# A change to a kernel

A Trainium2 kernel in raw Bass. Each change is traced through the code before it is run; then its result is given, and at the end why.

## The inputs

From the reference program:

~~~python
kernel_name = 'mk_gnn_ffn_d2_gnn_r32_798d24'
~~~

The reference program's inputs, by name, type and shape:

~~~text
x: float32 [3125, 256]
src: int32 [53125]
dst: int32 [53125]
edge_type_20: int32 [53125]
edge_weight1: float32 [53125, 1]
L0_gnn_weight: float32 [256, 256]
L0_gnn_bias: float32 [256]
L0_ffn_Wr: float32 [256, 8]
L0_ffn_br: float32 [8]
L0_ffn_W1: float32 [8, 256, 512]
L0_ffn_b1: float32 [8, 512]
L0_ffn_W2: float32 [8, 512, 256]
L0_ffn_b2: float32 [8, 256]
L0_ffn_gamma: float32 [256]
L0_ffn_beta: float32 [256]
L1_gnn_weight: float32 [20, 256, 256]
L1_ffn_W1: float32 [256, 1024]
L1_ffn_b1: float32 [1024]
L1_ffn_Wg: float32 [1024, 8]
L1_ffn_bg: float32 [8]
L1_ffn_Wd: float32 [8, 1024, 256]
L1_ffn_bd: float32 [8, 256]
~~~

## The kernel

This version passes the check below. Parts that the changes do not touch are left out, as marked.

~~~python
from contextlib import ExitStack
import concourse.bass as bass
from concourse import mybir
F32 = mybir.dt.float32
F32R = mybir.dt.float32r
I32 = mybir.dt.int32
ALU = mybir.AluOpType
ACT = mybir.ActivationFunctionType
AX = mybir.AxisListType
P = 128
N = 3125
D = 256
KD = D // P
NT = -(-N // P)
LAST = N - (NT - 1) * P
U = 5
IT = NT // U
NP = NT * P
E = 53125
CH = 4
GE = CH * P
NG = -(-E // GE)
ELAST = E - (NG - 1) * GE
RING = 4
R = 20
RP = R // 2
NE = 8
F0, F1 = 512, 1024
K0, K1 = F0 // P, F1 // P
NBLK = NG // 2
# ... lines 31 to 37 stand in the diff
ST = (N - NE) // P + NE
ZPARTS = 8
ZROWS = ST // ZPARTS
SC = 4
EPS = 1e-5
CAP = float(-(-N * 5 // (4 * NE)))
assert DENSE % 2 == 0 and DENSE * CH % PART == 0 and PART * NODES <= P and ST % ZPARTS == 0
assert NBLK % BATCH == 0 and NT == U * IT and NG % RING == 0 and ST % (2 * SC) == 0
def build(nc, x, src, dst, rel, ew, wg, bias, wr, br, w1, b1, w2, b2, gamma, beta,
          wrel, v1, c1, vg, cg, wd, bd, out):
    ctx = ExitStack()
    def sb(name, shape, dt=F32):
        return ctx.enter_context(nc.sbuf_tensor(name, shape, dt))
    def sem(name):
        return ctx.enter_context(nc.semaphore(name))
    passing = ExitStack()
    def passing_sem(name):
        passing_sems.append(passing.enter_context(nc.semaphore(name)))
        return passing_sems[-1]
# ... lines 57 to 59 left out
    def scratch(part):
        def run():
            with ExitStack() as own:
                part(lambda name, shape, dt=F32: own.enter_context(nc.sbuf_tensor(name, shape, dt)))
# ... lines 64 to 74 left out
    xn = sb("xn", [P, U, D])
# ... lines 76 to 78 left out
    before = sb("before", [P, P])
# ... lines 80 to 104 left out
    bank = [ctx.enter_context(nc.psum_tensor(f"bank{i}", [P, 512], F32)) for i in range(8)]
# ... lines 106 to 110 left out
    late = {}
# ... lines 112 to 165 left out
    def three_products(to, terms, before_term=None):
# ... lines 167 to 179 left out
    def front(own):
        raw, place = late["edges"], late["place"]
        weight = raw[:, 3, :].bitcast(F32)
        ef, column_i = own("ef", [P, 2, GE]), own("column_i", [P, GE], I32)
        node = late["node"]
        SRC, COLUMN = range(2)
        swap, lowest = own("swap", [P, NG]), own("lowest", [P, NG])
        lim_i, part_i, part = own("lim_i", [P, 2], I32), own("part_i", [P, 3], I32), own("part", [P, 3])
        w128 = own("w128", [P, 1])
        row_i, number_i = late["row_i"], own("number_i", [P, 1], I32)
        lim = own("lim", [P, 2])
        normal = own("p1_xn", [P, NT, D])
        PARTS = ((0, U), (U, 3 * U), (3 * U, NT))
        EVEN = (NG - 1) // 16 * 16
# ... lines 194 to 199 left out
        s_f, s_t, s_tab, s_ev = sem("edge_rows_ready"), sem("edges_transposed"), sem("spans_summed"), sem("edge_copies")
        s_bn, s_stat = sem("p1_bn_stats"), sem("p1_stat_step")
        s_xn, s_out = sem("p1_xn_ready"), sem("p1_rows_stored")
        with nc.Block() as block:
            @block.gpsimd
            def _(pool):
                nc.gpsimd.memset(ident[:, :], 0.0).then_inc(s_const, 1)
                pool.wait_ge(s_const, 1)
                nc.gpsimd.affine_select(out=ident[:, :], in_=ident[:, :], compare_op=ALU.not_equal, fill=1.0,
                                        base=0, pattern=[[-1, P]], channel_multiplier=1).then_inc(s_ident, 1)
                nc.gpsimd.memset(before[:, :], 1.0).then_inc(s_const, 1)
                nc.gpsimd.memset(ones[:, :], 1.0).then_inc(s_ident, 1)
                nc.gpsimd.iota(iota_i[:, :], pattern=[[1, P]], base=0, channel_multiplier=0).then_inc(s_ci, 1)
                nc.gpsimd.iota(base_i[:, :], pattern=[[P, NT]], base=0, channel_multiplier=0).then_inc(s_ci, 1)
                nc.gpsimd.iota(number_i[:, :], pattern=[[1, 1]], base=0, channel_multiplier=1).then_inc(s_ci, 1)
                pool.wait_ge(s_const, 2)
                nc.gpsimd.affine_select(out=before[:, :], in_=before[:, :], compare_op=ALU.is_gt, fill=0.0,
                                        base=0, pattern=[[1, P]], channel_multiplier=-1).then_inc(s_ident, 1)
                pool.wait_ge(s_ident, 3)
                nc.gpsimd.tensor_copy(valid[:, NT - 1:NT], before[:, LAST:LAST + 1]).then_inc(s_valid, 1)
# ... lines 220 to 226 stand in the diff
            @block.sync
            def _(sp):
                sp.wait_ge(s_pad, 4)
                for to, v in ((raw[:, 0, :], src), (raw[:, 1, :], rel), (raw[:, 2, :], dst),
                              (weight, ew.rearrange("e a -> (e a)"))):
                    for lo, hi in ((0, EVEN), (EVEN, NG - 1)):
                        sp.dma_start(to[lo:hi, :], v[lo * GE:hi * GE].rearrange("(g e) -> g e", e=GE))\
                            .then_inc(s_in, 16)
                    sp.dma_start(to[NG - 1:NG, 0:ELAST], v[(NG - 1) * GE:E].rearrange("(g e) -> g e", g=1))\
# ... lines 236 to 238 left out
                for c in range(IT - 1):
                    sp.wait_ge(s_xn, (c + 1) * U)
                    sp.dma_start(xn_d[c * U * P:(c + 1) * U * P, :].rearrange("(t p) d -> p t d", p=P),
                                 normal[:, c * U:(c + 1) * U, :]).then_inc(s_out, 16)
                sp.wait_ge(s_xn, NT - 1)
                sp.dma_start(xn_d[(NT - U) * P:(NT - 1) * P, :].rearrange("(t p) d -> p t d", p=P),
                             normal[:, NT - U:NT - 1, :]).then_inc(s_out, 16)
                sp.wait_ge(s_xn, NT)
                sp.dma_start(xn_d[(NT - 1) * P:N, :], normal[0:LAST, NT - 1, :]).then_inc(s_out, 16)
                sp.wait_ge(s_out, 16 * (IT + 1))
                sp.wait_ge(s_small, 32)
            @block.vector
            def _(dve):
# ... lines 252 to 271 left out
                for w in range(NT):
                    nc.vector.tensor_scalar(normal[:, w, :], x_all[:, w, :], mean[:, w:w + 1], rstd[:, w:w + 1],
                                            ALU.subtract, ALU.mult).then_inc(s_xn, 1)
# ... lines 275 to 281 left out
                nc.vector.tensor_reduce(lim[0:NG, 1:2], node[0:NG, :], AX.X, ALU.max).then_inc(s_f, 1)
# ... lines 283 to 333 left out
            def _(act):
                for i, (lo, hi) in enumerate(PARTS):
# ... lines 336 to 345 left out
                              allow_slow_non_contiguous=True).then_inc(s_later, 16)
                for tile, vec in ((gamma_s, gamma), (beta_s, beta), (cg_s, cg)):
                    act.dma_start(tile[:, :], vec.partition_broadcast(P)).then_inc(s_later, 16)
                act.wait_ge(s_in, 16 * 12)
# ... lines 350 to 355 stand in the diff
                act.wait_ge(s_later, 128)
    def first_sum():
        with ExitStack() as mine:
            def own(name, shape, dt=F32):
                return mine.enter_context(nc.sbuf_tensor(f"sum1_{name}", shape, dt))
            first_sum_program(own)
# ... lines 362 to 377 stand in the diff
        s_blank = passing_sem("sum1_last_rows_blank")
        BACKS = [range(t, min(t + TILES, NT)) for t in range(0, NT, TILES)]
        assert BACKS[-1] == range(NT - 1, NT)
        key, low = (shared[0:NG, RING * CH * D + i * GE:RING * CH * D + (i + 1) * GE].bitcast(I32) for i in range(2))
# ... lines 382 to 388 stand in the diff
        mask, off, at = own("mask", [P, PART]), own("off", [P, PART]), own("at", [P, 1])
        lim4 = own("lim4", [P, 2, CH])[0:DENSE]
# ... lines 391 to 399 stand in the diff
        s_got = [sem(f"sum1_rows_gathered{s}") for s in range(RING)]
        s_hot, s_sumT, s_turn = passing_sem("sum1_onehot_ready"), passing_sem("sum1_summed"), passing_sem("sum1_sum_copied")
        s_prod, s_acc, s_used = passing_sem("sum1_product"), passing_sem("sum1_added"), passing_sem("sum1_block_used")
        s_hot2, s_sumT2, s_turn2 = passing_sem("sum1_further_onehot"), passing_sem("sum1_further_summed"), passing_sem("sum1_further_copied")
        s_prod2, s_acc2 = passing_sem("sum1_further_product"), passing_sem("sum1_further_added")
# ... lines 405 to 411 stand in the diff
        s_opart, s_osum, s_oT = passing_sem("sum1_own_product"), passing_sem("sum1_own_sum_added"), passing_sem("sum1_own_turned")
        s_oturn, s_oprod, s_oacc = passing_sem("sum1_own_turned_copied"), passing_sem("sum1_own_times_wg"), passing_sem("sum1_own_added")
        acc = x_all
        def column(of, m):
            return of[:, m % CH, m // CH:m // CH + 1]
        def columns_of(d, of):
            return [column(of, m) for m in range(d * PART, (d + 1) * PART)]
        BESIDE = HALVES - 2
        def counted(k):
            return range(COLUMNS * k // BESIDE, COLUMNS * (k + 1) // BESIDE) if k < BESIDE else range(0)
        whole = [next(k for k in range(BESIDE) if (d + 1) * PART - 1 in counted(k)) for d in range(UNITS_D)]
        FIRST_STEPS = NT // 2
        def begun(k):
            return [d for d in range(UNITS_D) if whole[d] == k]
# ... lines 426 to 435 left out
        def sumT(b):
            return bank[b][:, 0:D].rearrange("p (k n) -> p k n", k=KD)
        with nc.Block() as block:
            @block.sync
            def _(sp):
                for c, tiles in enumerate(BACKS):
                    if c >= 2:
                        sp.wait_ge(s_rest, c - 1)
                    if tiles[-1] < NT - 1:
                        sp.dma_start(back[c % 2][:, 0:len(tiles), :], xn_d[tiles[0] * P:(tiles[-1] + 1) * P, :]
                                     .rearrange("(t p) d -> p t d", p=P)).then_inc(s_back[c % 2], 16)
                    else:
                        sp.wait_ge(s_blank, 1)
                        sp.dma_start(back[c % 2][0:LAST, 0, :], xn_d[(NT - 1) * P:N, :]).then_inc(s_back[c % 2], 16)
                empty_sorted(sp, s_tokens)
            @block.scalar
            def _(act):
                def keep_counts(m):
                    d, c = divmod(m, PART)
# ... lines 455 to 457 left out
                    nc.scalar.copy(counts[:, d % 2, :, c, :], bank[6 + m % 2][:, 0:KEYS]
                                   .rearrange("p (t n) -> p t n", t=NT)).then_inc(s_kept, 1)
                def turn(u):
                    act.wait_ge(s_sumT, u + 1)
                    nc.scalar.copy(turned[:, u % 2, :, :], sumT(u % 2)).then_inc(s_turn, 1)
                def keep_sums(d):
                    act.wait_ge(s_parts, d + 1)
# ... lines 465 to 473 stand in the diff
                            keep_counts(m)
                    turn(unit_of(k))
                    if k == 0:
                        for m in counted(k):
# ... lines 478 to 483 left out
            def _(pool):
                for n in range(NG - DENSE):
                    if n >= RING:
                        k = n // 2 - RING // 2
                        pool.wait_ge(s_sumT, unit_of(k) + 1)
                        pool.wait_ge(s_used, k + 1)
                    for j in range(CH):
# ... lines 491 to 493 left out
                        ).then_inc(s_got[n % RING], 16)
            @block.vector
            def _(dve):
                nodes = iota_row[:, None, :].to_broadcast([P, CH, P])
                link = Chain(dve, s_prep)
                def first_onehot(k):
                    if k >= 2:
                        dve.wait_ge(s_sumT, unit_of(k - 2) + 1)
# ... lines 502 to 507 left out
                def column_onehots(m):
                    if m >= DHOTS:
                        dve.wait_ge(s_count, m - DHOTS + 1)
# ... lines 511 to 513 left out
                def partial_onehot(d):
                    if d > 0:
                        dve.wait_ge(s_sumT, unit_of_dense(d - 1) + 1)
# ... lines 517 to 525 left out
                def further_windows(k):
# ... lines 527 to 529 left out
                    with dve.If(further > 0):
# ... lines 531 to 533 left out
                        with dve.Fori(0, further) as i:
# ... lines 535 to 547 left out
                            nc.vector.tensor_copy(turned[:, 2, :, :], sumT(5)).then_inc(s_turn2, 1)
# ... lines 549 to 567 left out
                def finish_dense(d):
                    u = unit_of_dense(d)
                    w = dve.value_load(spans_d[0:1, 0, d:d + 1], min_val=0, max_val=NT - 1)
                    tiles = dve.value_load(spans_d[0:1, 1, d:d + 1], min_val=0, max_val=NT)
                    finish(u, dense_masks, d, w)
                    with dve.If(tiles > 0):
                        before_u = dve.value_load(spans_d[0:1, 2, d:d + 1], min_val=0, max_val=UNITS_D * NT)
                        dve.wait_ge(s_acc, u + 1)
                        with dve.Fori(0, tiles) as i:
# ... lines 577 to 584 left out
                            with dve.Fori(0, NT) as t:
# ... lines 586 to 591 left out
                                for c, of in enumerate(columns_of(d, row_f)):
                                    pair = onehot[:, FURTHER_SET, c % 2, 0:2, :]
                                    if c >= 2:
                                        dve.wait_ge(s_ocount, (n * NT + t) * PART + c - 1)
# ... lines 596 to 599 left out
                                dve.wait_ge(s_ocount, (n * NT + t) * PART + PART)
# ... lines 601 to 605 left out
                            nc.vector.tensor_copy(turned[:, 2, :, :], sumT(5)).then_inc(s_oturn, 1)
# ... lines 607 to 625 left out
                    nc.vector.tensor_copy(wide[:, :], late["wide_i"][:, :])
                    link(nc.vector.tensor_copy(off[:, :], late["off_i"][:, :]))
# ... lines 628 to 680 left out
                def places():
                    dve.wait_ge(s_wide, 1)
                    lowest = bank[7][:, 0:COLUMNS]
                    w128, low_from, low_before = (bank[7][:, COLUMNS + i * UNITS_D:COLUMNS + (i + 1) * UNITS_D]
                                                  for i in range(3))
                    link(nc.vector.tensor_tensor(key_f[:, :, :], key_f[:, :, :],
                                                 lowest.rearrange("p (g j) -> p j g", j=CH), ALU.subtract))
                    nc.vector.tensor_scalar(from_d[:, :], low_from, number[:, :], None, ALU.is_le)
                    nc.vector.tensor_scalar(before_d[:, :], low_before, number[:, :], None, ALU.is_gt)
                    link(nc.vector.tensor_tensor(v_all[:, :, :], lowest.rearrange("p (d c) -> p d c", c=PART),
                                                 mask[:, None, :].to_broadcast([P, UNITS_D, PART]), ALU.mult))
# ... lines 692 to 694 left out
                    link(nc.vector.tensor_copy(v_i[:, :], v_f[:, NODE, :]))
                    link(nc.vector.tensor_scalar(v_i[:, :], v_i[:, :], P - 1, None, ALU.bitwise_and))
                    link(nc.vector.tensor_copy(v_f[:, COLUMN, :], v_i[:, :]))
                    nc.vector.tensor_tensor(v_f[:, BASE, :], v_f[:, NODE, :], w128, ALU.subtract)
# ... lines 699 to 708 stand in the diff
                            dve.wait_ge(s_rest, c + 1)
                            nc.vector.memset(back[c % 2][:, 0, :], 0.0).then_inc(s_blank, 1)
                by_key = Chain(dve, s_key)
                def edge(i):
                    return late["edges"][0:NG, i, :]
                def word(i):
                    return late["keys"][0:NG, i * GE:(i + 1) * GE]
                def pack(n):
                    SRC, REL, DST, EW = range(4)
                    if n == 0:
                        by_key(nc.vector.tensor_scalar(key, edge(REL), 1.0, None, ALU.add))
                        by_key(nc.vector.tensor_scalar(key, key, PLACE_BITS, None, ALU.logical_shift_left))
                        by_key(nc.vector.tensor_tensor(key, key, late["place"][0:NG, :], ALU.bitwise_or))
# ... lines 722 to 740 left out
                def add_bias(c):
                    dve.wait_ge(s_acc, unit_of(BIAS_AT + c))
                    part = acc[:, c * U:(c + 1) * U, :]
                    nc.vector.tensor_tensor(part, part, late["bias_s"][:, None, :].to_broadcast([P, U, D]), ALU.add)\
                        .then_inc(s_bias, 1)
                    dve.wait_ge(s_bias, c + 1)
                def new_tokens(i):
                    dve.wait_ge(s_zero, 16 * i)
                    nc.vector.tensor_scalar(token_column(), late["row_i"][:, i * ZROWS:(i + 1) * ZROWS], float(NP), None,
                                            ALU.add).then_inc(s_tokens, 1)
                TOKENS_AT, BIAS_AT, PACK_AT = 4, 13, 18
# ... lines 752 to 766 stand in the diff
                    for d in closed(k):
                        partial_onehot(d)
                    if TOKENS_AT < k < TOKENS_AT + ZPARTS:
                        new_tokens(k - TOKENS_AT)
                    if BIAS_AT <= k < BIAS_AT + IT:
# ... lines 772 to 776 left out
                        finish_dense(d)
            @block.tensor
            def _(pe):
                def count(m):
# ... lines 781 to 801 stand in the diff
                    for half in range(KD):
                        last = nc.tensor.matmul(to, turned[:, slot, half, :], late["wg_s"][:, half, :],
                                                start=(half == 0), stop=(half == KD - 1))
                    return last
                def multiply(d, t):
                    if t == 0:
                        pe.wait_ge(s_kept, (d + 1) * PART)
                        if d > 0:
                            pe.wait_ge(s_sums, d)
                    if d == 0 and t % TILES == 0:
                        pe.wait_ge(s_rest, t // TILES + 1)
                    of = counts[:, d % 2, t, :, :].rearrange("p c n -> p (c n)")
                    to = bank[4][0:VIRTUAL, 0:D]
                    nc.tensor.matmul(to, of, xn_h[:, t, :], start=(t == 0), stop=False, skip_group_check=True)
                    last = nc.tensor.matmul(to, of, xn_l[:, t, :], start=False, stop=(t == NT - 1),
# ... lines 817 to 819 left out
                def sum_parts(d):
# ... lines 821 to 827 left out
                    last.then_inc(s_sumT, 1)
# ... lines 829 to 833 left out
                def again(d):
                    tiles = pe.value_load(spans_d[0:1, 1, d:d + 1], min_val=0, max_val=NT)
                    with pe.If(tiles > 0):
                        before_u = pe.value_load(spans_d[0:1, 2, d:d + 1], min_val=0, max_val=UNITS_D * NT)
                        with pe.Fori(0, tiles) as i:
                            n = before_u + i
                            with pe.Fori(0, NT) as t:
                                for c in range(PART):
                                    pe.wait_ge(s_ohot, (n * NT + t) * PART + c + 1)
                                    pair = onehot[:, FURTHER_SET, c % 2, 0:2, :]
                                    nc.tensor.matmul(bank[5][:, 0:P], pair[:, 0, :], pair[:, 1, :], start=(c == 0),
                                                     stop=(c == PART - 1)).then_inc(s_ocount, 1)
                                pe.wait_ge(s_okept, n * NT + t + 1)
                                nc.tensor.matmul(bank[5][:, D:2 * D], own_counts[:, :],
                                                 xn_h[:, ds(t, 1), :].rearrange("p a d -> p (a d)").bitcast(F32),
                                                 start=True, stop=False)
                                nc.tensor.matmul(bank[5][:, D:2 * D], own_counts[:, :],
                                                 xn_l[:, ds(t, 1), :].rearrange("p a d -> p (a d)").bitcast(F32),
                                                 start=False, stop=True).then_inc(s_opart, 1)
                            pe.wait_ge(s_osum, (n + 1) * (NT + 1))
                            for half in range(KD):
                                last = nc.tensor.matmul(sumT(5)[:, half, :], own_sum[:, half * P:(half + 1) * P],
                                                        ident[:, :], start=True, stop=True)
                            last.then_inc(s_oT, 1)
                            pe.wait_ge(s_oturn, n + 1)
                            times_wg(2, bank[5][:, D:2 * D]).then_inc(s_oprod, 1)
                        pe.nop()
                    pe.nop()
                def sum_block(k, between):
                    u, g = unit_of(k), DENSE + 2 * k
                    further = pe.value_load(spans[0:1, 2, g:g + 1], min_val=0, max_val=NT - 1)
                    pe.wait_ge(s_hot, k + 1)
                    if u >= 2:
                        pe.wait_ge(s_turn, u - 1)
                    sum_rows(k % 2, k, sumT(u % 2), between).then_inc(s_sumT, 1)
                    with pe.If(further > 0):
                        pe.wait_ge(s_hot, max(k + 1, 2))
                        before_k = pe.value_load(before_i[0:1, g:g + 1], min_val=0, max_val=NG * NT)
                        with pe.Fori(0, further) as i:
                            n = before_k + i + 1
                            pe.wait_ge(s_hot2, n)
                            sum_rows(FURTHER_SET, k, sumT(5), ()).then_inc(s_sumT2, 1)
                            pe.wait_ge(s_turn2, n)
                            times_wg(2, bank[5][:, D:2 * D]).then_inc(s_prod2, 1)
                        pe.nop()
                    pe.nop().then_inc(s_used, 1)
                pe.wait_ge(s_lim, 1)
                for q in range(2):
                    for j in range(CH):
                        last = nc.tensor.matmul(bank[6][0:1, (q * CH + j) * DENSE:(q * CH + j + 1) * DENSE],
                                                lim4[:, q, j:j + 1], ident[0:DENSE, 0:DENSE], start=True, stop=True)
                last.then_inc(s_ends, 1)
                pe.wait_ge(s_row, 1)
                nc.tensor.matmul(bank[7][:, 0:COLUMNS + 3 * UNITS_D], ones[0:1, :], wide_row[:, :], start=True, stop=True)\
                    .then_inc(s_wide, 1)
                for k in range(HALVES):
                    sum_block(k, counted(k) if k > 0 else ())
                    if k == 0:
                        for m in counted(k):
                            count(m)
                    for d in dense_at(k):
                        sum_parts(d)
                    for d in closed(k):
                        for t in range(FIRST_STEPS, NT):
                            multiply(d, t)
                    for d in begun(k):
                        for t in range(FIRST_STEPS):
# ... lines 901 to 905 left out
    def second_sum():
        with ExitStack() as mine:
            def own(name, shape, dt=F32):
                return mine.enter_context(nc.sbuf_tensor(f"sum3_{name}", shape, dt))
            second_sum_program(own)
    def second_sum_program(own):
# ... lines 912 to 915 left out
        EARLY_SLOTS, LATE_SLOTS = 2, 3
# ... lines 917 to 919 left out
        s_got = [sem(f"sum3_rows_gathered{s}") for s in range(LATE_SLOTS)]
        s_back = [sem(f"sum3_early_back{s}") for s in range(EARLY_SLOTS)]
# ... lines 922 to 929 left out
        with nc.Block() as block:
            @block.sync
            def _(sp):
                for h in range(NBLK):
# ... lines 934 to 936 left out
                    sp.dma_start(early_ring[:, h % EARLY_SLOTS], early_rows[h // BATCH, h % BATCH])\
                        .then_inc(s_back[h % EARLY_SLOTS], 16)
# ... lines 939 to 943 left out
            def _(pool):
                for h in range(NBLK):
# ... lines 946 to 948 left out
                    for k in range(LATE):
# ... lines 950 to 952 left out
                        ).then_inc(s_got[h % LATE_SLOTS], 16)
# ... lines 954 to 996 left out
            def _(pe):
                def product(slot, h, b, first):
                    for k in range(CLASSES):
                        if first and k == 0:
                            pe.wait_ge(s_back[h % EARLY_SLOTS], 16 * (h // EARLY_SLOTS + 1))
                        if first and k == EARLY:
                            pe.wait_ge(s_got[h % LATE_SLOTS], 16 * LATE * (h // LATE_SLOTS + 1))
# ... lines 1004 to 1020 left out
    def transposed_norm():
        xTh, xTl = late["xTh"], late["xTl"]
        full = shared[:, 0:U * D].rearrange("p (u k n) -> p u k n", u=U, k=KD)
        s_xn, s_T = sem("ln2_xn_ready"), sem("ln2_transposed")
        s_xT, s_xTl = sem("ln2_head_ready"), sem("ln2_rest_ready")
        with nc.Block() as block:
# ... lines 1027 to 1031 left out
            def _(dve):
                row_stats(dve, "ln2")
                def one_pass(it, first):
                    for u in range(U):
# ... lines 1036 to 1038 left out
                        normalise(xn[:, u, :], x_all, w).then_inc(s_xn, 1)
# ... lines 1040 to 1051 left out
            def _(pe):
                def one_pass(it, first, last_pass):
                    for u in range(U):
                        w = it * U + u
                        pe.wait_ge(s_xn, w + 1)
# ... lines 1057 to 1066 left out
            def _(act):
                def one_pass(it, first):
                    for u in range(U):
# ... lines 1070 to 1073 left out
                        turned = tslot(u).rearrange("p (k n) -> p k n", k=KD)
                        nc.scalar.copy(full[:, u, :, :], turned)
                        nc.scalar.copy(xTh[:, :, ds(w * P, P)], turned).then_inc(s_xT, 1)
# ... lines 1077 to 1084 left out
    def routing(own):
# ... lines 1086 to 1097 left out
        with nc.Block() as block:
# ... lines 1099 to 1155 left out
            def _(act):
# ... lines 1157 to 1162 left out
                for i in range(2):
                    nc.scalar.copy(w1_h[:, i, :, :], w1_raw[:, i, :, :]).then_inc(s_w1h, 1)
# ... lines 1165 to 1197 left out
    def top2_ffn(own):
# ... lines 1199 to 1216 left out
        SLICE = GE // CLASSES
# ... lines 1218 to 1224 left out
        with nc.Block() as block:
# ... lines 1226 to 1272 left out
            def _(act):
# ... lines 1274 to 1285 left out
                for a, to in enumerate((srcrel_i, dst_s, ew_s)):
                    act.wait_ge(s_edgeT, a + 1)
                    for q in range(2):
                        for z in range(2):
                            part = slice(z * SLICE, (z + 1) * SLICE)
# ... lines 1291 to 1294 left out
            def _(dve):
# ... lines 1296 to 1302 left out
                def compare(n):
# ... lines 1304 to 1306 left out
                    if block < RUN:
                        def half(ap, up, h):
# ... lines 1309 to 1314 left out
                    else:
                        def half(ap, h):
# ... lines 1317 to 1385 left out
    def relational_table(own):
        xTh, xTl = late["xTh"], late["xTl"]
        STAGES, BANKS, SLOTS = 5, 5, 5
# ... lines 1389 to 1393 left out
        s_xn, s_T, s_xTh, s_xT = sem("p3_xn_ready"), sem("p3_transposed"), sem("p3_xT_head"), sem("p3_xT_ready")
# ... lines 1395 to 1398 left out
        s_got = [sem(f"p3_early_gathered{i}") for i in range(SLOTS)]
# ... lines 1400 to 1405 left out
        def turned(w):
# ... lines 1407 to 1413 left out
        with nc.Block() as block:
            @block.sync
            def _(sp):
                for b in range(EARLY * NB):
                    i = b % SLOTS
                    sp.wait_ge(s_got[i], 16 * BATCH * (b // SLOTS + 1))
# ... lines 1420 to 1423 left out
            def _(pool):
                for b in range(EARLY * NB):
# ... lines 1426 to 1431 left out
                    for n in range(BATCH):
# ... lines 1433 to 1435 left out
                        ).then_inc(s_got[i], 16)
            @block.tensor
            def _(pe):
                def transpose_tile(w):
                    pe.wait_ge(s_xn, w + 1)
# ... lines 1441 to 1446 left out
                def one_pass(it, first):
                    for m in range(ROUND):
# ... lines 1449 to 1457 left out
                        part = slice(w * P, (w + 1) * P)
# ... lines 1459 to 1467 left out
            def _(act):
# ... lines 1469 to 1473 left out
                def store(it, m):
# ... lines 1475 to 1477 left out
                    act.dma_start(rel_d[w * P:w * P + n, ds((it * 2 + h) * (2 * D), 2 * D)],
                                  stage[0:n, m % STAGES, :].bitcast(I32)).then_inc(s_out[m % STAGES], 16)
# ... lines 1480 to 1483 left out
                def head_of_tile(w):
                    act.wait_ge(s_T, w + 1)
                    nc.scalar.copy(xTh[:, :, w * P:(w + 1) * P], by_feature(turned(w))).then_inc(s_xTh, 1)
                def heads_of_weights(i, turn):
                    act.wait_ge(s_raw[i], 16 * KD * (turn + 1))
                    nc.scalar.copy(wh[:, i, :, :], weights(i)).then_inc(s_wh, 1)
                def one_pass(it, first, last_load, last_heads):
                    for m in range(ROUND):
# ... lines 1492 to 1494 left out
                        if m % 2 == 0:
# ... lines 1496 to 1498 left out
                            nc.scalar.copy(stage[:, m % STAGES, :], bank[m % BANKS][:, :]).then_inc(s_copied[0], 1)
# ... lines 1500 to 1522 left out
            def _(dve):
                def normalise_tile(w):
                    if w >= U:
                        dve.wait_ge(s_T, w - U + 1)
                    normalise(xn[:, w % U, :], x_all, w).then_inc(s_xn, 1)
                def rest(w):
                    dve.wait_ge(s_xTh, w + 1)
                    part = slice(w * P, (w + 1) * P)
# ... lines 1531 to 1566 left out
    def choose_logits(own):
# ... lines 1568 to 1581 left out
        s_step, s_xn, s_T = sem("p4_step"), sem("p4_xn_ready"), sem("p4_transposed")
# ... lines 1583 to 1588 left out
        def turned(u, first):
# ... lines 1590 to 1594 left out
        with nc.Block() as block:
# ... lines 1596 to 1604 left out
            def _(pe):
                def transpose_tile(c, u, first):
                    w = c * U + u
                    pe.wait_ge(s_xn, w + 1)
# ... lines 1609 to 1664 left out
            def _(act):
                def head_of_tile(c, u, first=False):
                    w = c * U + u
                    act.wait_ge(s_T, w + 1)
                    nc.scalar.copy(xTh[:, :, columns(c, u * P, P)], by_feature(turned(u, first))).then_inc(s_xTh, 1)
                def copy_logits(c, h, first):
# ... lines 1671 to 1673 left out
                    nc.scalar.copy(lT[:, h * HALF:(h + 1) * HALF], bank[4 + h][0:2 * NE, 0:HALF]).then_inc(s_lT, 1)
# ... lines 1675 to 1689 left out
                nc.scalar.copy(v1_h[:, :, :], late["v1_raw"]).then_inc(s_wh, 1)
# ... lines 1691 to 1700 left out
            def _(dve):
# ... lines 1702 to 1714 left out
                def normalise_tile(c, u, first):
                    if not first:
                        dve.wait_ge(s_T, (c - 1) * U + u + 1)
                    nc.vector.tensor_scalar(xn[:, u, :], x_all[:, ds(c * U + u, 1), :]
                                            .rearrange("p a d -> p (a d)"), mv[:, u:u + 1], rs[:, u:u + 1],
                                            ALU.subtract, ALU.mult).then_inc(s_xn, 1)
# ... lines 1721 to 1781 left out
    def dispatch(own):
# ... lines 1783 to 1789 left out
        base = own("ds_base", [P, NE])
# ... lines 1791 to 1794 left out
        s_xn, s_put = sem("ds_xn_ready"), [sem(f"ds_scattered{u}") for u in range(U)]
# ... lines 1796 to 1798 left out
        with nc.Block() as block:
            @block.vector
            def _(dve):
# ... lines 1802 to 1856 left out
                for w in range(NT):
# ... lines 1858 to 1861 left out
                    nc.vector.tensor_scalar(rows[:, u, 0:D], x_all[:, w, :], mean[:, w:w + 1], rstd[:, w:w + 1],
                                            ALU.subtract, ALU.mult).then_inc(s_xn, 1)
# ... lines 1864 to 1874 left out
            def _(pool):
                pool.wait_ge(s_pos, 1)
                for w in range(NT):
                    n = P if w < NT - 1 else LAST
                    pool.wait_ge(s_xn, w + 1)
# ... lines 1880 to 1882 left out
                for u in range(U):
                    pool.wait_ge(s_put[u], 16 * IT)
    @scratch
    def sorted_experts(own):
# ... lines 1887 to 1900 left out
        with nc.Block() as block:
# ... lines 1902 to 1973 left out
            def _(dve):
                def split(c, i, first, second=False):
# ... lines 1976 to 1978 left out
                    for u in range(SC):
# ... lines 1980 to 1985 left out
                        part = slice(u * P, (u + 1) * P)
                        nc.vector.tensor_copy(xTh[:, i, :, part], rows).then_inc(s_xTh, 1)
# ... lines 1988 to 2023 left out
    def combine(own):
        y = own("cb_rows", [P, NT, D])
        s_in, s_add, s_out = [sem(f"cb_rows_loaded{c}") for c in range(IT)], sem("cb_added"), sem("cb_stored")
        with nc.Block() as block:
            @block.scalar
            def _(act):
# ... lines 2030 to 2033 left out
                act.dma_start(y[0:LAST, NT - 1, :], y_d[(NT - 1) * P:N, :]).then_inc(s_in[IT - 1], 16)
            @block.vector
            def _(dve):
                for w in range(NT):
                    c = w // U
                    n = P if w < NT - 1 else LAST
                    if w % U == 0:
                        dve.wait_ge(s_in[c], 16 if c < IT - 1 else 32)
# ... lines 2042 to 2045 left out
            def _(sp):
# ... lines 2047 to 2054 left out
                sp.wait_ge(s_out, 16 * (IT + 1))
# ... lines 2056 to 2064 left out
    live, count = [], [0]
    def allocate(*buffers):
        def run():
            live.append(ExitStack())
            for name, shape, dt in buffers:
                count[0] += 1
                late[name] = live[-1].enter_context(nc.sbuf_tensor(f"{name}_{count[0]}", shape, dt))
        return run
    def release():
        live.pop().close()
    late["v1_raw"] = shared[:, 0:KD * F1].rearrange("p (k n) -> p k n", k=KD)
    transposed = (("xTh", [P, KD, NP], F32R), ("xTl", [P, KD, NP], F32R))
    parts = [
# ... lines 2078 to 2085 stand in the diff
        transposed_norm, passing.close,
        allocate(("w1_h", [P, 2, KD, F0], F32R), ("w1_l", [P, 2, KD, F0], F32R), ("b1_s", [P, 2, K0], F32), ("b2c", [P, D], F32)),
        routing, top2_ffn,
        release,
# ... lines 2090 to 2102 left out
        for part in parts:
# ... lines 2104 to 2121 left out
~~~

## The check

Each version is built for the chip and then run in the instruction-level simulator with its race detector on. The run must end, and the outputs must be finite and agree with the reference within bounds. A version can fail by a data race, a semaphore race, a deadlock, NaN or inf, wrong values, a read of memory that it has not written, or a refusal by the build. The simulator fills memory that was never written with NaN and refuses most reads of bytes that still belong to an earlier tile.

## Change 1, to the kernel above

~~~diff
--- before.py
+++ after.py
@@ -31,7 +31,7 @@
 CLASSES, EARLY = 8, 4
 BATCH = 4
 NB = NBLK // BATCH
-DENSE, PART, NODES = 40, 10, 12
+DENSE, PART, NODES = 44, 11, 11
 RUN = 64
 WORDS, PLACE_BITS, LOW = 3, 6, 20
 COMPARES = [(block, block >> d) for block in (2, 4, 8, 16, 32, 64) for d in range(1, block.bit_length())]
@@ -220,7 +220,7 @@
                 nc.gpsimd.memset(valid[:, 0:NT - 1], 1.0)
                 nc.gpsimd.memset(late["zeros"][:, :], 0.0).then_inc(s_z, 1)
                 nc.gpsimd.iota(row_i[:, :], pattern=[[1, ST]], base=0, channel_multiplier=ST).then_inc(s_z, 1)
-                nc.gpsimd.iota(late["wide_i"][:, :], pattern=[[1, NT * NODES]], base=0, channel_multiplier=0)
+                nc.gpsimd.iota(late["wide_i"][:, :], pattern=[[1, NT * NODES + NT * NODES % 2]], base=0, channel_multiplier=0)
                 nc.gpsimd.iota(late["off_i"][:, :], pattern=[[-NODES, PART]], base=0, channel_multiplier=1)
                 nc.gpsimd.iota(place[:, :].rearrange("p (b e) -> p b e", e=RUN), pattern=[[0, GE // RUN], [1, RUN]],
                                base=0, channel_multiplier=0)
@@ -350,6 +350,11 @@
                 for to, m in ((ef[0:NG, SRC, :], 0), (node[0:NG, :], 2)):
                     nc.scalar.copy(to, raw[0:NG, m, :]).then_inc(s_cast, 1)
                 for n, (to, groups) in enumerate(((src_i, NG), (late["node_T"], DENSE), (dst_rel, NG))):
+                    if n == 2:
+                        for c in range(IT):
+                            act.wait_ge(s_xn, (c + 1) * U)
+                            part = slice(c * U, (c + 1) * U)
+                            nc.scalar.copy(late["xn_h"][:, part, :], normal[:, part, :]).then_inc(s_ev, 1)
                     act.wait_ge(s_t, n + 1)
                     nc.scalar.copy(to[:, :, :], bank[n][:, 0:CH * groups].rearrange("p (j g) -> p j g", j=CH))\
                         .then_inc(s_ev, 1)
@@ -362,16 +367,16 @@
     def first_sum_program(own):
         HALVES, COLUMNS = (NG - DENSE) // 2, DENSE * CH
         UNITS_D, KEYS, VIRTUAL = COLUMNS // PART, NT * NODES, PART * NODES
+        EVEN = KEYS + KEYS % 2
         SETS, DHOTS = 3, 10
         FURTHER_SET, BCH = SETS - 1, 2 * CH
         onehot = own("onehot", [P, SETS, 2, CH, P])
         turned = own("turned", [P, 3, KD, P])
-        hot_row, hot_key = own("hot_row", [P, DHOTS, P], F32R), own("hot_key", [P, DHOTS, KEYS], F32R)
+        hot_row, hot_key = own("hot_row", [P, DHOTS, P], F32R), own("hot_key", [P, DHOTS, EVEN], F32R)
         counts = own("counts", [P, 2, NT, PART, NODES], F32R)
         spare = xn[:, :, :].rearrange("p u d -> p (u d)")
         sums_s, own_sum, hot_sum, own_counts = spare[:, 0:D], spare[:, D:2 * D], spare[:, 2 * D:2 * D + P], spare[:, 2 * D + P:3 * D]
-        xn_h = own("xn_h", [P, NT, D], F32R)
-        xn_l = own("xn_l", [P, NT, D], F32R)
+        xn_h, xn_l = late["xn_h"], own("xn_l", [P, NT, D], F32R)
         TILES = 4
         back = [shared[:, RING * CH * D:].rearrange("p (t d) -> p t d", d=D), xn[:, 0:TILES, :]]
         s_back = [passing_sem(f"sum1_rows_back{i}") for i in range(2)]
@@ -382,7 +387,7 @@
         srcrel_flat, dst_flat, ew_flat = (of[:, :, :].rearrange("p a b -> p (a b)") for of in (srcrel_i, dst_s, ew_s))
         part_i, key_f, row_f, tile_f = (of[:, at:at + COLUMNS].rearrange("p (j g) -> p j g", j=CH) for of, at in (
             (srcrel_flat, NG + 3 * UNITS_D), (dst_flat, 2 * PART), (ew_flat, 0), (ew_flat, COLUMNS)))
-        node_f, wide = late["node_T"], own("wide", [P, KEYS])
+        node_f, wide = late["node_T"], own("wide", [P, EVEN])
         dst_v, from_d, before_d = own("dst_v", [P, UNITS_D]), own("from_d", [P, UNITS_D]), own("before_d", [P, UNITS_D])
         v_f, v_i = own("v_f", [P, 4, UNITS_D]), own("v_i", [P, UNITS_D], I32)
         v_all = own("v_all", [P, UNITS_D, PART])
@@ -391,9 +396,10 @@
         first_use = onehot[0:1, FURTHER_SET].rearrange("p z j n -> p (z j n)")
         ends = first_use[:, 0:3 * COLUMNS].rearrange("p (i n) -> p i n", i=3)
         unit = first_use[:, 3 * COLUMNS:3 * COLUMNS + 10 * UNITS_D].rearrange("p (i n) -> p i n", i=10)
-        unit_i = first_use[:, 640:640 + 3 * UNITS_D].rearrange("p (i n) -> p i n", i=3).bitcast(I32)
-        wide_row = first_use[:, 688:688 + COLUMNS + 3 * UNITS_D]
-        before_f = first_use[:, 896:896 + NG]
+        used = 3 * COLUMNS + 10 * UNITS_D
+        unit_i = first_use[:, used:used + 3 * UNITS_D].rearrange("p (i n) -> p i n", i=3).bitcast(I32)
+        wide_row = first_use[:, used + 3 * UNITS_D:used + 6 * UNITS_D + COLUMNS]
+        before_f = own_sum[0:1, 0:NG]
         spans_d = srcrel_flat[0:1, 0:3 * UNITS_D].rearrange("p (i n) -> p i n", i=3)
         before_i = srcrel_flat[0:1, 3 * UNITS_D:3 * UNITS_D + NG]
         own_dst, own_tile = dst_flat[:, 0:PART], dst_flat[:, PART:2 * PART]
@@ -405,7 +411,7 @@
         s_key, s_tokens, s_bias = passing_sem("sum1_key_step"), passing_sem("sum1_tokens_written"), passing_sem("sum1_bias_added")
         s_prep, s_lim, s_ends = passing_sem("sum1_column_step"), passing_sem("sum1_column_limits"), passing_sem("sum1_limits_turned")
         s_row, s_wide = passing_sem("sum1_limits_row"), passing_sem("sum1_limits_everywhere")
-        s_head, s_rest = passing_sem("sum1_row_heads"), passing_sem("sum1_row_rests")
+        s_rest = passing_sem("sum1_row_rests")
         s_dhot, s_count, s_kept = passing_sem("sum1_column_onehots"), passing_sem("sum1_column_counted"), passing_sem("sum1_counts_copied")
         s_parts, s_sums, s_mhot = passing_sem("sum1_partial_sums"), passing_sem("sum1_partial_sums_copied"), passing_sem("sum1_partial_onehot")
         s_ohot, s_ocount, s_okept = passing_sem("sum1_own_onehots"), passing_sem("sum1_own_counted"), passing_sem("sum1_own_counts_copied")
@@ -465,9 +471,6 @@
                     if d > 0:
                         act.wait_ge(s_sumT, unit_of_dense(d - 1) + 1)
                     nc.scalar.copy(sums_s[0:VIRTUAL, :], bank[4][0:VIRTUAL, 0:D]).then_inc(s_sums, 1)
-                for c, tiles in enumerate(BACKS):
-                    act.wait_ge(s_back[c % 2], 16 * (c // 2 + 1))
-                    nc.scalar.copy(xn_h[:, tiles[0]:tiles[-1] + 1, :], back[c % 2][:, 0:len(tiles), :]).then_inc(s_head, 1)
                 for k in range(HALVES):
                     if k > 0:
                         for m in counted(k):
@@ -699,10 +702,11 @@
                     link(nc.vector.tensor_tensor(v_f[:, SHIFT, :], v_f[:, COLUMN, :], low_before, ALU.is_lt))
                     link(nc.vector.scalar_tensor_tensor(out=dst_v[:, :], in0=v_f[:, SHIFT, :], scalar=-float(P),
                                                         in1=v_f[:, BASE, :], op0=ALU.mult, op1=ALU.add))
-                def row_rests():
-                    for c, tiles in enumerate(BACKS):
+                def row_rests(*parts):
+                    for c in parts:
+                        tiles = BACKS[c]
                         part = slice(tiles[0], tiles[-1] + 1)
-                        dve.wait_ge(s_head, c + 1)
+                        dve.wait_ge(s_back[c % 2], 16 * (c // 2 + 1))
                         nc.vector.tensor_tensor(xn_l[:, part, :], back[c % 2][:, 0:len(tiles), :],
                                                 xn_h[:, part, :].bitcast(F32), ALU.subtract).then_inc(s_rest, 1)
                         if c == len(BACKS) - 3:
@@ -752,15 +756,19 @@
                 limits()
                 first_onehot(0)
                 sources()
+                row_rests(0)
                 unit_limits()
+                row_rests(1)
                 first_onehot(1)
                 places()
                 for m in counted(0):
                     column_onehots(m)
-                row_rests()
+                row_rests(2)
                 for k in range(HALVES):
                     for m in counted(k + 1):
                         column_onehots(m)
+                    if k < 2:
+                        row_rests(3 + 2 * k, 4 + 2 * k)
                     if 0 < k < HALVES - 1:
                         first_onehot(k + 1)
                     further_windows(k)
@@ -781,21 +789,21 @@
                     pe.wait_ge(s_dhot, m + 1)
                     if m >= 2:
                         pe.wait_ge(s_kept, m - 1)
-                    nc.tensor.matmul(bank[6 + m % 2][:, 0:KEYS], hot_row[:, m % DHOTS, :], hot_key[:, m % DHOTS, :],
+                    nc.tensor.matmul(bank[6 + m % 2][:, 0:EVEN], hot_row[:, m % DHOTS, :], hot_key[:, m % DHOTS, :],
                                      start=True, stop=True).then_inc(s_count, 1)
                 def sum_rows(slot, k, to, between):
                     between = list(between)
-                    for half in range(KD):
-                        for n in range(BCH):
-                            z, j = divmod(n, CH)
-                            place = 2 * k + z
-                            if slot != FURTHER_SET and half == 0 and j == 0:
-                                pe.wait_ge(s_got[place % RING], (place // RING + 1) * (16 * CH))
+                    for n in range(BCH):
+                        z, j = divmod(n, CH)
+                        place = 2 * k + z
+                        if slot != FURTHER_SET and j == 0:
+                            pe.wait_ge(s_got[place % RING], (place // RING + 1) * (16 * CH))
+                        for half in range(KD):
                             last = nc.tensor.matmul(to[:, half, :], ring[:, place % RING, j, half * P:(half + 1) * P],
                                                     onehot[:, slot, z, j, :], start=(n == 0), stop=(n == BCH - 1),
                                                     skip_group_check=True)
-                            if n % 2 and between:
-                                count(between.pop(0))
+                        if between and n < BCH - 1:
+                            count(between.pop(0))
                     assert not between
                     return last
                 def times_wg(slot, to):
@@ -2078,8 +2086,8 @@
         allocate(("keys", [P, 4 * GE], I32)),
         allocate(("zeros", [P, ZROWS * (D + 1)], F32), ("edges", [P, 4, GE], I32), ("place", [P, GE], I32),
                  ("wg_s", [P, KD, D], F32), ("bias_s", [P, D], F32),
-                 ("node", [P, GE], F32), ("node_T", [P, CH, DENSE], F32), ("row_i", [P, ST], I32),
-                 ("wide_i", [P, NT * NODES], I32), ("off_i", [P, PART], I32)),
+                 ("xn_h", [P, NT, D], F32R), ("node", [P, GE], F32), ("node_T", [P, CH, DENSE], F32), ("row_i", [P, ST], I32),
+                 ("wide_i", [P, NT * NODES + NT * NODES % 2], I32), ("off_i", [P, PART], I32)),
         front, first_sum,
         release,
         allocate(*transposed),
~~~

### Trace

1. Hunks in order.
 - Constants: DENSE, PART, NODES go from 40, 10, 12 to 44, 11, 11.
 - `wide_i` iota: width padded to an even number.
 - Front, scalar engine: five copies from `normal` into `late["xn_h"]`, placed before the third transposed copy. Each increments `s_ev`.
 - First sum: `EVEN` pads `hot_key` and `wide`. `xn_h` comes from `late`.
 - The views `unit_i` and `wide_row` move inside `first_use`. `before_f` moves to `own_sum[0:1, 0:NG]`.
 - `s_head` and the scalar copies of heads are removed.
 - `row_rests` takes parts and waits on `s_back`. Its calls are spread out.
 - `count` uses EVEN columns. `sum_rows` swaps its two loops.
 - The allocation gains `xn_h` and a padded `wide_i`.

2. Constants. NG = ceil(53125/512) = 104, and 44 is even. 44·4 = 176 is divisible by 11, giving UNITS_D = 16. PART·NODES = 121 ≤ 128. HALVES = (104−44)/2 = 30 and BESIDE = 28. KEYS = 275 and EVEN = 276, so one count output takes 1104 bytes, inside a 2 KiB bank. The asserts hold. NG − DENSE = 60 gathered blocks, which is 2·30.

3. Counts placed beside a block. `counted(k)` spans 176k/28 to 176(k+1)/28, so 6 or 7 columns. k = 0 gives 0..5 (6). k = 1 gives 6..11 (6). k = 27 gives 169..175 (7). The new `sum_rows` pops once for each n < 7, which is 7 at most, so `assert not between` holds. For k = 28 and 29 the list is empty.

4. The pad column of `hot_key`. `wide` is converted from `wide_i` in full width (`wide[:, :]`, `late["wide_i"][:, :]`), and both are 276 wide. The compare that writes `hot_key` is in left-out lines 511 to 513, so its width is not shown. `keep_counts` reads only `0:KEYS`, so the pad product is not used.

5. Front copies. Does `act.wait_ge(s_xn, (c + 1) * U)` complete? The vector loop `for w in range(NT)` increments `s_xn` 25 times, and the waits are 5, 10, ..., 25. Whether those increments depend on the third `s_ev` copy lies in left-out lines 252 to 271. The printed text shows only a `lim` reduce after the loop. `s_ev` now reaches 2, then 7, then 8. No printed line waits for it; a wait for 3 in a left-out line could be met by a head copy. This stays undecided.

6. Are the heads complete at rows 53 to 127 of the last tile? The copy takes `normal[:, part, :]` in full, and the vector op writes all 128 partitions of `normal`. The rest on those rows is a zeroed `back` row minus the head, as `s_blank` orders. Heads there are no longer zero unless left-out lines make them so, but head + rest is zero again up to rounding. No failure shows here.

7. Views in `first_use`, which has 2·4·128 = 1024 floats. `ends` takes 0..527 and `unit` takes 528..687, so `used` = 688. `unit_i` takes 688..735. `wide_row` takes 736..959, which is 224 = 176 + 48, the width the broadcasting matmul uses. None overlap, and all fit. The matmul output of 224 columns fits bank 7.

8. `before_f` in `own_sum`. `spare` is `xn` flattened, and `own_sum` is `spare[:, D:2 * D]`, so `before_f` is partition 0, floats 256..359 of `xn`. Who else writes there? `back` is `[shared..., xn[:, 0:TILES, :]]` with TILES = 4, so `back[1]` is floats 0..1023 of `xn`, on all partitions. `before_f` lies within tile index 1 of `back[1]`.

9. When is `back[1]` filled? BACKS has parts 0-3, 4-7, 8-11, 12-15, 16-19, 20-23 and 24, so c = 0..6. The sync loop waits only `if c >= 2`. The c = 1 DMA into `back[1][:, 0:4, :]` is therefore issued at block start with no wait. c = 3 waits for `s_rest` ≥ 2 and c = 5 for `s_rest` ≥ 4.

10. When is `before_f` used? Its writer and reader are in left-out lines 628 to 680, among the vector preparation. It is the float form of `before_i`, which shares the `before` prefix sums over NG groups. The PE and the vector `further_windows(k)` use `before_i` from k = 0, so the work falls in the preparation `limits(); first_onehot(0); sources(); row_rests(0); unit_limits(); row_rests(1); ...; places()`. Does any order hold against the c = 1 DMA? The first vector wait on `s_back[1]` is in `row_rests(1)`, after `unit_limits()`. `row_rests(0)` waits only on `s_back[0]`. The Trainium skill's DMA page says that a DMA's data is known to have landed only when its full semaphore increment has arrived, and that DMAs on the same queue are not ordered in completion. `s_back[0]` therefore says nothing about c = 1.

11. Would a later position help? After `row_rests(1)`, `s_rest` = 2 releases the c = 3 DMA into the same bytes, and the vector engine waits for it only in `row_rests(3, 4)` at k = 0. That call comes after all of the preparation. Every place in the preparation thus meets a DMA write in flight on `xn` floats 256..359 of partition 0. The old `before_f`, `first_use[:, 896:896 + NG]`, was in `onehot`, where no DMA writes. The finding is two unordered writers of one byte range, with possible damage to `before_f` or to the c = 1 rows.

12. Swapped loops in `sum_rows`. Both halves lie in one bank: `bank[b][:, 0:D]`, half 0 in columns 0..127 and half 1 in 128..255. At n = 0, half 0 runs with start, then half 1 with start. The skill's PSUM page says a start matmul clears the written bits of the whole 2 KiB bank in the quadrants written. At n = 1, half 0 finds its bits clear and overwrites its n = 0 product. `skip_group_check=True` silences a check but does not alter the bits. Half 0 loses the first 128 edges of every block pair, so the values are finite and wrong. Previously half 0 was complete before half 1 started, so cleared bits did no harm.

13. Remaining places. The gather wait for z = 1 still precedes its first read at n = 4. `xn_l` part 6 is produced at k = 1 (`row_rests(5, 6)`), and `multiply` waits on `s_rest` for it only when `d == 0`. The space total cannot be formed from the printed lines.

14. Weighing. Two faults are present on every run: the unordered DMA and vector accesses on `xn` early in the first-sum block (steps 9 to 11), and the lost product in PSUM (step 12), which is seen only when outputs are compared. The race comes first in time and is reported by the detector during the run. The forecast is a data race, with wrong values as the next candidate should the unseen writer of `before_f` be ordered in some way.

Verdict before the run: it fails with a data race (chance of passing: 2 in 100).

### Result

The version failed with a data race.

~~~text
RaceCondition: Single-core race (core 0)
WRITE(xn) without proper synchronization with prior op WRITE(xn) that updates sum1_rows_back1 to 16, but this WRITE only waited on sum1_rows_back1 >= 0. The prior op is SDMA packets on HWDGE queue of SP (qSPDynamicHW) engines 0,1,2,3,4,5,6,7,8,9,10,11,12,13,14,15 (#21 on engine 0).
Prior Instruction I-328 :  SP DMACopy out=[dt.float32@xn_set:[[1280, 128], [256, 4], [1, 256]]] in=[dt.float32@xn_d_set+131072:[[256, 128], [32768, 4], [1, 256]]] queue=qSPDynamicHW mode=Copy oob_is_err=True cce_op=AluOpType.bypass single_packet=False ant_dge_precooked=True  update:S[sum1_rows_back1]+=16
Current Instruction I-1787 : DVE TensorCopy wait:S[sum1_column_step]>=31 out=[dt.float32@xn_set+256:[[1280, 1], [1, 104]]] in=[dt.int32@spans_set+312:[[416, 1], [1, 104]]]  update:S[sum1_column_step]++1
~~~

## Trying a fix

Steps 8 to 11 found this: I-1787 writes `before_f` at `xn_set+256` with `sum1_rows_back1` awaited only to 0, beside I-328. It needs bytes outside `back[1]`; the fifth tile of `xn` is. Step 12's second start must go too, since it clears half 0's bits.

~~~diff
--- before.py
+++ after.py
@@ -400,5 +400,5 @@
         unit_i = first_use[:, used:used + 3 * UNITS_D].rearrange("p (i n) -> p i n", i=3).bitcast(I32)
         wide_row = first_use[:, used + 3 * UNITS_D:used + 6 * UNITS_D + COLUMNS]
-        before_f = own_sum[0:1, 0:NG]
+        before_f = spare[0:1, TILES * D:TILES * D + NG]
         spans_d = srcrel_flat[0:1, 0:3 * UNITS_D].rearrange("p (i n) -> p i n", i=3)
         before_i = srcrel_flat[0:1, 3 * UNITS_D:3 * UNITS_D + NG]
@@ -801,5 +801,5 @@
                         for half in range(KD):
                             last = nc.tensor.matmul(to[:, half, :], ring[:, place % RING, j, half * P:(half + 1) * P],
-                                                    onehot[:, slot, z, j, :], start=(n == 0), stop=(n == BCH - 1),
+                                                    onehot[:, slot, z, j, :], start=(n == 0 and half == 0), stop=(n == BCH - 1),
                                                     skip_group_check=True)
                         if between and n < BCH - 1:
~~~

`before_f` moves to floats 1024 to 1127 of `xn`; `back[1]` and the printed `spare` views end at 1023. One start per block pair clears the bank, so half 1's first product overwrites and both halves then accumulate. No space is added. The risks are a left-out user of that fifth tile, an unseen `s_ev` wait, or a fault in the spread `row_rests` calls that the race hid. A pass is more likely than not. Chance of passing: 80 in 100.

The patched version passed the check.

The pass confirms that nothing the check sees conflicts with `before_f` on its new floats; the patched version was not run on a chip. The patch cures both places and keeps the swapped loops. Neither hunk was tested alone, so the need for the `start` edit rests on the PSUM rule and not on a run. The forecast's "the printed `spare` views end at 1023" is wrong: they end at 767, and only `back[1]` reaches 1023. "Must go" overstates: the former loop order would also serve.

## Why change 1 failed

The rule, stated in the message, is that a vector write needs proper synchronization with an earlier DMA write to the same bytes. The Trainium skill's DMA page adds that only the full increment shows the data landed. Before the change `before_f` lay in `onehot`, where no printed DMA writes. On a chip the late DMA could replace values in `before_f`, or the copy could spoil a row that `xn_l` needs.

For the second place, the PSUM page gives the rule: a start clears the written bits of the whole bank in its quadrants, so two groups interleaved there cannot each begin with their own start. Before the change half 0 had ended before half 1 started.

The trace in hindsight. The trace's forecast was right, by the right cause. Steps 8 to 10 decided it: the byte range, the unguarded c = 1 DMA and the first `s_back[1]` wait. The recount gives 16 units, `used` = 688, `wide_row` at 736..959, 7 parts.

The message settles the writer's place relative to that wait. Steps 4, 5 and 10 rested on left-out lines. So did step 6's "Heads there are no longer zero": what `x_all` holds on those rows is not printed. The patched version keeps the lines that steps 4 and 5 doubted, and the check reports nothing against them.

Step 12's second fault follows from the PSUM page. The failing version is reported only for the race, and no output of it is shown. The patched version removes it with a single start per bank, and its outputs agree with the reference.

To carry over. When a scratch view is moved into a shared buffer, list every other view of those bytes, DMA destinations included, and find the wait that orders each pair of uses. A DMA that comes first must be known complete before an engine writes the scratch, and a DMA that comes later must be ordered after the engines' last use of the scratch. When accumulation loops are swapped, check whether two open groups with `start=True` share a PSUM bank and a 32-partition quadrant.
